# A change to a kernel

A Trainium2 kernel in raw Bass. Each change is traced through the code before it is run; then its result is given, and at the end why.

## The inputs

From the reference program:

~~~python
kernel_name = 'mk_gnn_resnorm_d2_gnn_r8_7a89f3'
~~~

The reference program's inputs, by name, type and shape:

~~~text
x: float32 [12500, 64]
src: int32 [400000]
dst: int32 [400000]
edge_attr_64: float32 [400000, 64]
L0_gnn_W_fc: float32 [128, 64]
L0_gnn_b_fc: float32 [64]
L0_gnn_W_res: float32 [64, 64]
L0_gnn_b_res: float32 [64]
L1_gnn_Wm1: float32 [64, 64]
L1_gnn_bm1: float32 [64]
L1_gnn_We1: float32 [64, 64]
L1_gnn_be1: float32 [64]
L1_gnn_Ws1: float32 [64, 64]
L1_gnn_bs1: float32 [64]
L1_gnn_Wm2: float32 [64, 64]
L1_gnn_bm2: float32 [64]
L1_gnn_We2: float32 [64, 64]
L1_gnn_be2: float32 [64]
L1_gnn_Ws2: float32 [64, 64]
L1_gnn_bs2: float32 [64]
~~~

## The kernel

This version passes the check below. Parts that the changes do not touch are left out, as marked.

~~~python
from contextlib import ExitStack
import concourse.bass as bass
from concourse import mybir
F32 = mybir.dt.float32
F16 = mybir.dt.float16
BF16 = mybir.dt.bfloat16
I32 = mybir.dt.int32
I16 = mybir.dt.int16
U8 = mybir.dt.uint8
ALU = mybir.AluOpType
ACT = mybir.ActivationFunctionType
ENG = mybir.EngineType
AX = mybir.AxisListType
P = 128
EPS = 1e-5
WD = 4
N_NODES, N_EDGES = 12500, 400000
BLOCKS = -(-N_NODES // P)
REGIONS = ((0, 1, 0), (2, 1, 1), (8, 2, 1), (30, 4, 1))
FIRST = ((8, 8), (24, 4), (32, 3), (192, 2))
END = 76
WITH = 38
WPB = P // WD
def runs():
    found, step = [], 0
    for n, (b, wd, k) in enumerate(REGIONS):
        end = REGIONS[n + 1][0] if n + 1 < len(REGIONS) else END
        node = b * P
        for nodes, deep in ((((end - b) * P, k),) if k else FIRST):
            found.append((node, wd, nodes // wd, deep, step))
            node += nodes
            step += nodes // wd * deep
        assert node == end * P
    return found, step
def regions():
    found, (all_runs, _) = [], runs()
    for n, (b, wd, k) in enumerate(REGIONS):
        end = REGIONS[n + 1][0] if n + 1 < len(REGIONS) else END
        inside = [run for run in all_runs if b * P <= run[0] < end * P]
        deeps = [max(run for run in inside if run[0] <= node)[3] for node in range(b * P, (b + 2) * P, WD)]
        found.append((b - REGIONS[0][0], end - b, wd, (deeps[0:WPB], deeps[WPB:2 * WPB]), inside[0][4]))
    return found
def step_constants():
    import numpy as np
    found, steps = runs()
    cols = -(-steps // P)
    first = np.full(cols * P, 1.0e6, np.float32)
    offset = np.zeros(cols * P, np.float32)
    for node, wd, windows, k, s0 in found:
        q = np.arange(windows * k)
        first[s0 + q] = node + q // k * wd
        offset[s0 + q] = q % k * P
    return np.ascontiguousarray(np.stack([first.reshape(cols, P).T, offset.reshape(cols, P).T], axis=1))
def gnn_program(nc, step_c, x, src, dst, edge_attr, W_fc, b_fc, W_res, b_res,
                Wm1, bm1, We1, be1, Ws1, bs1, Wm2, bm2, We2, be2, Ws2, bs2, out):
    N, D = x.shape
    E = src.shape[0]
    assert (N, E) == (N_NODES, N_EDGES)
    T = E // P
    FULL, REST = N // P, N % P
    NPAD = BLOCKS * P
    B0 = REGIONS[0][0]
    DB = END - B0
    ITERS = DB // 2
    D0, D1 = B0 * P, END * P
    REG, (RUNS, CSTEPS) = regions(), runs()
    BACK = max(k for _, _, _, k, _ in RUNS)
    CG = -(-CSTEPS // P)
    HIS = BLOCKS
    WIN = HIS * WD
    HALF = HIS // 2
    G, GW = 6, 8
    GI = WITH
    SG = -(-(T + BLOCKS - 1) // P)
    SPAD = SG * P
    BESIDE = 2 * GI * G
    LISTED = 1 + 2 * GI * (G + 1)
    ADDED = LISTED + 2 * (ITERS - GI)
    TP, TC = 125, T // 125
    EG = 5
    GROUPS = T // EG
    EB = 8
    LAG = 4
    ESTEPS = -(-(GROUPS + BLOCKS - 1) // EB) * EB
    ES = -(-(ESTEPS + 1) // P)
    NB = 7
    NITER = BLOCKS // NB
    F1 = D + 1
    FAR = 1.0e6
    FAR_E = 4.0e4
    NONE = 1000.0
    BITS, WIDE = 14, 1 << 14
    MID_S, MID_B = SPAD // 2, T // 2
    LOW, VC = 64, 2 * TC + 1
    CH = 512 // VC
    CW = CG * P
    spans_of = [(s0, (REG + [(0, 0, 0, 0, CW)])[n + 1][4], wd) for n, (_, _, wd, _, s0) in enumerate(REG)]
    PIECES = 16
    HB, RING = 4, 16
    AHEAD = RING - HB + 1
    at_once = lambda wd: HB if wd == WD else 2 * HB
    YW, YW0 = BLOCKS * 3 * D // 2, BLOCKS * 3 * F1 // 2
    RINGS = RING * (P + WIN) // 2
    UNION = max(2 * CW + RINGS, 3 * CW)
    PATH = ES * P + P
    SETS = SPAD // G
    STEPS = SETS * GW + ES * P
    MORE = (SETS - 2 * GI) // 2
    BG, BC = -(-SG // 4), -(-CG // 4)
    BE = -(-TC // 4)
    assert TP * TC == T and GROUPS * EG == T and BLOCKS % NB == 0
    assert 3 * CG >= 64 and 4 * CG >= BLOCKS
    assert UNION >= YW >= BLOCKS * D and G * F1 <= 512 and 0 < GI <= ITERS and all(b <= 2 * GI or b - n >= 2 * GI for n, b in ((r[1], r[0] + r[1]) for r in REG)) and B0 >= 0 and DB % 2 == 0 and WPB % HB == 0
    assert all(n % 2 == 0 and s0 % P == 0 and sum(d) * WD // wd % RING == 0 for _, n, wd, ds, s0 in REG for d in ds) and HIS % 2 == 0 and (SETS - SETS % 2) * G >= T + BLOCKS - 1
    ctx = ExitStack()
    with ctx:
        def sb(name, shape, dt=F32):
            return ctx.enter_context(nc.sbuf_tensor(name, shape, dt))
        def sem(name):
            return ctx.enter_context(nc.semaphore(name))
        def sems(name, n):
            return [sem(f"{name}{i}") for i in range(n)]
        x_pad = nc.dram_tensor("x_pad", [NPAD, D], F32).ap()
        x1_tab = nc.dram_tensor("x1_tab", [NPAD, D], F32).ap()
        y_tab = [nc.dram_tensor(f"y_tab{w}", [NPAD, 3 * w], BF16).ap() for w in (F1, D)]
        y_tab.append(y_tab[1])
        a_dram = [nc.dram_tensor(f"a_dram{j}", [ITERS, 2, P, HALF * P], F16).ap() for j in range(2)]
        both_dram = nc.dram_tensor("both_dram", [E], I32).ap()
        path_dram = nc.dram_tensor("path_dram", [PATH], I16).ap()
        steps_dram = nc.dram_tensor("steps_dram", [SPAD + ES * P], U8).ap()
        base_dram = nc.dram_tensor("base_dram", [ES * P], F32).ap()
        acc_all = sb("acc", [P, 2 + BLOCKS, F1])
        acc = acc_all[:, 2:2 + BLOCKS, :]
        feat, degree = acc[:, :, 0:D], acc[:, :, D:F1]
        early = sb("early", [P, YW0])
        msg = sb("msg", [P, 2 * G, 3 * F1], BF16)
        abuf = sb("abuf", [P, 2, HIS * P], F16)
        union = sb("union", [P, UNION])
        code_g = sb("code_g", [P, SPAD], F16)
        src_g = sb("src_g", [P, SPAD], I16)
        path = sb("path", [1, PATH], I16)
        steps = sb("steps", [1, GW + STEPS], U8)
        base_e = sb("base_e", [P, ES * P])
        rel_e = sb("rel_e", [P, EB, EG, 2], F16)
        ident = sb("ident", [P, P])
        lane16 = sb("lane16", [P, WIN], F16)
        lanef = sb("lanef", [P, P])
        epst = sb("epst", [P, 1])
        twofold = sb("twofold", [P, D])
        zpad = sb("zpad", [P - REST, D])
        idx = sb("idx", [P, 2 * G], I32)
        hot_g = sb("hot_g", [P, 2 * G, P], F16)
        part_d = sb("part_d", [P, 2, F1])
        step_no = sb("step_no", [P, SG])
        sc = sb("sc", [P, 2, CG])
        small = sb("small", [P, 19, CG])
        tiles = sb("tiles", [P, 10, TC + 1])
        pick_c = sb("pick_c", [P, VC], F16)
        pick_g = sb("pick_g", [P, 2 * TC + 2], F16)
        pick_e = sb("pick_e", [P, TC // EG + 1], F16)
        gidx = sb("gidx", [P, 3, CG], I32)
        rdeg = sb("rdeg", [P, BLOCKS])
        w_in = sb("w_in", [F1, 2, D])
        w_y0 = sb("w_y0", [P, 2, D])
        w_cat = sb("w_cat", [P, 2, 2, D])
        bme = sb("bme", [P, 2, 3, D])
        ps = ctx.enter_context(nc.psum_tensor("ps", [P, 8, 512], F32))
        af = abuf[:, :, :].rearrange("p a c -> p (a c)").bitcast(F32)
        accf = acc[:, :, :].rearrange("p b d -> p (b d)")
        easf = early[:, :]
        eas = early[:, 0:BLOCKS * D].rearrange("p (b d) -> p b d", d=D)
        smallf = small[:, :, :].rearrange("p a b -> p (a b)")
        code_h, code_l = union[:, 0:CW], union[:, CW:2 * CW]
        twice_h, twice_l = (t.bitcast(F16).rearrange("p (s u) -> p s u", u=2) for t in (code_h, code_l))
        hot_c = union[:, 2 * CW:2 * CW + RINGS].bitcast(F16).rearrange("p (s c) -> p s c", s=RING)
        y_of = [early[:, :], union[:, 0:YW], union[:, 0:YW]]
        width_of = [F1, D, D]
        yparts = [t.bitcast(BF16).rearrange("p (b c d) -> p b c d", c=3, d=w) for t, w in zip(y_of, width_of)]
        ycols = [t.bitcast(BF16).rearrange("p (b c) -> p b c", c=3 * w) for t, w in zip(y_of, width_of)]
        TW, HALO = TC * P, BACK * P
        dsts = af[0:TP, 0:HALO + TW].bitcast(I32)
        srcs = af[0:TP, HALO + TW:HALO + 2 * TW].bitcast(I32)
        rows_ct = af[:, HALO + 2 * TW:HALO + 2 * TW + CW].bitcast(I32)
        before_ct = af[:, HALO + 2 * TW:HALO + 2 * TW + CW]
        rows_g, rel_gf = af[:, 0:SPAD].bitcast(I32), af[:, SPAD:2 * SPAD]
        src_gf = af[:, 0:SPAD]
        tmp_c = union[:, 2 * CW:3 * CW]
        rows_c, dst_c = code_h.bitcast(I32), code_l.bitcast(I32)
        assert HALO + 2 * TW + CW <= HIS * P and 2 * SPAD <= HALO + 2 * TW and 2 * SPAD + CW <= HIS * P
        halves = lambda t, frm, n: t[0:TP, frm:frm + n // 2]
        dst16 = halves(union, 0, HALO + TW).bitcast(I16)
# ... lines 192 to 197 left out
        LATE = BLOCKS * D - SPAD // 2 - ES * P
        in_g = accf[:, LATE:LATE + SPAD // 2].bitcast(F16)
        above_e, in_e = (accf[:, LATE + SPAD // 2 + k * ES * P // 2:LATE + SPAD // 2 + (k + 1) * ES * P // 2].bitcast(F16)
                         for k in range(2))
        assert LATE >= 2 * SG * TC + ES * (TC // EG)
        found_c = accf[:, 0:CH * TC].rearrange("p (g c) -> p g c", c=TC)
        hit_g, lane_g = (accf[:, k * SG * TC:(k + 1) * SG * TC].rearrange("p (g c) -> p g c", c=TC) for k in range(2))
        hit_e = accf[:, 2 * SG * TC:2 * SG * TC + ES * (TC // EG)].rearrange("p (g c) -> p g c", c=TC // EG)
        sums = hot_g[:, :, :].rearrange("p s c -> p (s c)").bitcast(F32)
        earlier, ones_t = sums[0:TP, 0:TP], sums[0:TP, TP:TP + P]
        def c_ps(b):
            return ps[:, b, 0:CH * VC].rearrange("p (g v) -> p g v", v=VC)
        GP = 9
        def g_ps(b):
            return ps[:, (4, 5, 7)[b], 0:GP * (2 * TC + 2)].rearrange("p (g v) -> p g v", v=2 * TC + 2)
        e_ps = ps[:, 6, 64:64 + ES * (TC // EG + 1)].rearrange("p (g v) -> p g v", v=TC // EG + 1)
        assert CH * VC <= 512 and GP * (2 * TC + 2) <= 512 and 2 * GP < SG <= 3 * GP and CG <= 4 * CH and CW // 2 <= TW
        dst_e = easf[:, 0:EG * GROUPS].rearrange("p (g j) -> p g j", j=EG)
# ... lines 216 to 221 left out
        FB = 512 // D
        FOLDS = -(-BLOCKS // FB)
        U, XT = NB * D, NB * P
        used = [HIS * P // 2]
        def norm_tile(n, parts=P):
            used[0] += 2 * n
            assert used[0] <= HIS * P
            return [af[0:parts, used[0] - k * n:used[0] - (k - 1) * n] for k in (2, 1)]
        per_block = lambda tiles: [t.rearrange("p (b d) -> p b d", d=D) for t in tiles]
        x_tiles = [[af[:, 2 * SPAD + (2 * n + k) * XT:2 * SPAD + (2 * n + k + 1) * XT] for k in range(2)] for n in range(3)]
        assert 2 * SPAD + 6 * XT <= HIS * P
        x_pairs = [t.rearrange("p (b c) -> p b c", c=2 * D) for t in x_tiles[0]]
        x_turned_t = x_tiles[1]
# ... lines 235 to 247 left out
        trT = sb("trT", [64, P], I16)[:, :]
        trB = sb("trB", [64, P], U8)[:, :]
        trF = sb("trF", [64, P])[:, :]
        mu, root, rstd = (smallf[:, k * CG:k * CG + BLOCKS] for k in (0, 4, 8))
        s_const = sem("s_const")
        s_v = sem("s_v")
        s_zero = sem("s_zero")
        s_w = sem("s_w")
        s_sc = sem("s_sc")
# ... lines 257 to 266 left out
        s_path = sem("s_path")
        s_path_in = sem("s_path_in")
        e_in = sems("e_in", EB)
        e_rel = sems("e_rel", EB)
# ... lines 271 to 335 left out
        s_out = sem("s_out")
        block = ctx.enter_context(nc.Block())
        mark = {}
        HALVES = NITER // 2
        XITER = HALVES
        x_blocks = lambda i: slice(i * 2 * NB, (i + 1) * 2 * NB)
        assert NITER % 2 == 0
        blocks_of = lambda i: slice(i * NB, (i + 1) * NB)
        wide_nb = lambda t: t.unsqueeze(2).to_broadcast([P, NB, D])
        all_nb = lambda t: t.unsqueeze(1).to_broadcast([P, NB, D])
        def steps_upto(wd, deeps):
            each = [k * (WD // wd) for half in deeps for k in half]
            upto = [sum(each[:n]) for n in range(2 * WPB + 1)]
            return (upto[0:WPB + 1], upto[WPB:]), upto[2 * WPB]
        def turned_ps(h, rows):
            return ps[0:rows, 2 * h:2 * h + 2, :].rearrange("p k c -> p (k c)")[:, 0:XT]
        def x_product_ps(h):
            return ps[:, 4 + 2 * h:6 + 2 * h, :].rearrange("p k c -> p (k c)")[:, 0:2 * U].rearrange("p (b d) -> p b d", d=D)
        def product_ps(h, c):
            return ps[:, 4 + 2 * h:6 + 2 * h, :].rearrange("p k c -> p (k c)")[:, 0:2 * U]\
                .rearrange("p (b c d) -> p b c d", c=2, d=D)[:, :, c, :]
        def tile_ps(r, j, k):
            return ps[:, 6 + j, k * width_of[r]:(k + 1) * width_of[r]]
        def load(engine, frm, n, top):
            _, v = nc.values_load_multi_w_load_instructions(
                path[0:1, bass.ds(frm, n)], engines=(engine,), min_val=0, max_val=top,
                skip_runtime_bounds_check_because="clamped to this range when the path was made")
            return v
        def load_blocks(frm, n):
            words = steps[0:1, :].bitcast(I32)
            _, packed = nc.values_load_multi_w_load_instructions(
                words[0:1, bass.ds(frm, n // 4)], engines=(ENG.DVE,), min_val=0,
                max_val=(BLOCKS - 1) * 0x01010101,
                skip_runtime_bounds_check_because="four block numbers, each clamped when the path was made")
            return [nc.s_assert_within(b, 0, BLOCKS - 1, skip_runtime_bounds_check_because="one of the four block numbers")
                    for v in packed for b in (v & 0x7F, (v >> 8) & 0x7F, (v >> 16) & 0x7F, v >> 24)]
        def flat(v):
            return v.rearrange("p b d -> p (b d)")
        @block.vector
        def _(dve):
            V = nc.vector
            count = [0]
            def step(ins, name=None):
                count[0] += 1
                ins.then_inc(s_v, 1)
                dve.wait_ge(s_v, count[0])
                if name:
                    mark[name] = count[0]
            V.memset(steps[0:1, 0:GW + SETS * GW], 0).then_inc(s_zero, 1)
            V.memset(w_cat[:, :, :, :], 0.0).then_inc(s_zero, 1)
            V.memset(w_y0[:, :, :], 0.0).then_inc(s_zero, 1)
            dve.sem_inc(e_add, EB)
            for free in [*d_red, *b_red, *(y for z in gred for y in z), *s_add]:
                dve.sem_inc(free, 1)
            dve.wait_ge(s_const, CONSTS)
            by_step = lambda t: t.rearrange("p (g e) -> p g e", e=P)
            over = lambda t, n, m=P: t.unsqueeze(2).to_broadcast([P, n, m])
            lane0 = step_no[0:TP, 0:1]
            quad, node, blast, bfirst, spans, upto, upper = (tiles[0:TP, k, :] for k in range(7))
            quad_i, blast_i, bfirst_i = (tiles[0:TP, k, :].bitcast(I32) for k in range(7, 10))
            step_q = small[:, 1, 0:SG]
            tail = tiles[0:TP, 5, TC:TC + 1]
            step(V.memset(dsts[0:1, 0:HALO], -1000))
            step(V.tensor_scalar(earlier, lanef[0:TP, 0:TP], lane0, None, ALU.is_gt))
            step(V.memset(ones_t, 1.0))
            step(V.tensor_scalar(step_q, step_no[:, :], -float(MID_S), None, ALU.add))
            step(V.tensor_scalar(upper[:, 0:1], lane0, float(TP - 1), float(WIDE), ALU.is_ge, ALU.mult))
            dve.wait_ge(stored[0], 16)
            dve.wait_ge(stored[1], 16)
            ends = dsts.rearrange("p (t e) -> p t e", e=P)[:, HALO // P - 1:HALO // P + TC, P - 1]
            starts = dsts.rearrange("p (t e) -> p t e", e=P)[:, HALO // P:HALO // P + TC, 0]
            step(V.tensor_copy(quad, ends))
            step(V.tensor_single_scalar(quad_i, ends, LOW.bit_length() - 1, op=ALU.arith_shift_right))
            step(V.tensor_copy(pick_c[0:TP, 0:TC], quad_i[:, 1:TC + 1]))
            step(V.tensor_single_scalar(quad_i, ends, LOW - 1, op=ALU.bitwise_and))
            step(V.tensor_copy(pick_c[0:TP, TC:2 * TC], quad_i[:, 1:TC + 1]))
            step(V.tensor_copy(pick_c[0:TP, 2 * TC:VC], lane0))
            step(V.tensor_tensor(upper[:, 1:2], quad[:, TC:TC + 1], upper[:, 0:1], ALU.add))
            dve.wait_ge(s_row, 1 + len(RUNS))
            step(V.tensor_scalar(above_c[0:TP, :], first_c[0:TP, :], upper[:, 1:2], None, ALU.is_gt))
            step(V.tensor_scalar(in_c[0:TP, :], first_c[0:TP, :], quad[:, 0:1], None, ALU.is_gt))
            step(V.tensor_tensor(in_c[0:TP, :], in_c[0:TP, :], above_c[0:TP, :], ALU.subtract), "in_c")
            step(V.tensor_copy(dst16, dsts))
            dve.wait_ge(s_sc, 16)
            dve.wait_ge(s_pick, 1)
            for b in range(-(-CG // CH)):
                cols = slice(b * CH, min(b * CH + CH, CG))
                n = cols.stop - cols.start
                at, last = c_ps(b)[:, 0:n, :], found_c[:, 0:n, :]
                step(V.tensor_scalar(last, at[:, :, 0:TC], float(LOW), None, ALU.mult))
                step(V.tensor_tensor(last, last, at[:, :, TC:2 * TC], ALU.add))
                step(V.tensor_tensor(last, last, over(sc[:, 0, cols], n, TC), ALU.is_lt))
                step(V.tensor_reduce(small[:, 5, cols], last, AX.X, ALU.add))
                step(V.scalar_tensor_tensor(small[:, 6, cols], at[:, :, 2 * TC], float(TC), small[:, 5, cols],
                                            ALU.mult, ALU.add))
            step(V.tensor_scalar(small[:, 6, :], small[:, 6, :], float(T - 1), None, ALU.min))
            step(V.tensor_copy(gidx[:, 1, :], small[:, 6, :]), "c_tile")
# ... lines 433 to 468 left out
            n_more = smallf[:, 15 * CG:15 * CG + 1]
            step(V.tensor_scalar(n_more, ps[:, 6, 1:2], float(GW - 1 - BESIDE), 0.0, ALU.add, ALU.max))
            step(V.tensor_copy(gidx[:, 0, 0:1], n_more))
            step(V.tensor_single_scalar(gidx[:, 0, 0:1], gidx[:, 0, 0:1], GW.bit_length() - 1,
                                        op=ALU.arith_shift_right))
            step(V.tensor_copy(n_more, gidx[:, 0, 0:1]))
# ... lines 475 to 486 left out
            GE = TC // EG
# ... lines 488 to 493 left out
            step(V.tensor_tensor(upper[:, 1:2], quad[:, GE:GE + 1], upper[:, 0:1], ALU.add))
            step(V.tensor_scalar(above_e[0:TP, :], step_g[0:TP, 0:ES * P], upper[:, 1:2], None, ALU.is_gt))
            step(V.tensor_scalar(in_e[0:TP, :], step_g[0:TP, 0:ES * P], quad[:, 0:1], None, ALU.is_gt))
            step(V.tensor_tensor(in_e[0:TP, :], in_e[0:TP, :], above_e[0:TP, :], ALU.subtract), "in_e")
            tile_n, blk_n, past_n, base_n, hit_n = (small[:, k, 0:SG] for k in range(7, 12))
# ... lines 499 to 514 left out
            step(V.scalar_tensor_tensor(base_n, blk_n, float(P), past_n, ALU.mult, ALU.add))
            e_left, e_grp, e_blk, e_base, e_hit = (small[:, k, 0:ES] for k in (2, 3, 4, 5, 12))
            dve.wait_ge(s_pick, 4)
            step(V.tensor_tensor(hit_e, e_ps[:, :, 0:GE], over(step_q[:, 0:ES], ES, GE), ALU.is_lt))
            step(V.tensor_reduce(e_hit, hit_e, AX.X, ALU.add))
            step(V.scalar_tensor_tensor(e_left, e_ps[:, :, GE], float(GE), e_hit, ALU.mult, ALU.add))
            step(V.tensor_scalar(e_grp, e_left, float(GROUPS - 1), None, ALU.min))
            step(V.tensor_tensor(e_blk, step_no[:, 0:ES], e_left, ALU.subtract))
            step(V.tensor_scalar(e_blk, e_blk, float(BLOCKS - 1), None, ALU.min))
            step(V.tensor_scalar(e_base, e_left, float(GROUPS), -FAR_E, ALU.is_ge, ALU.mult))
# ... lines 525 to 571 left out
            step(V.tensor_tensor(w_in[0:D, 1, :], w_in[0:D, 1, :], ident[0:D, 0:D], ALU.add))
            dve.wait_ge(s_path_in, 64)
            dve.wait_ge(s_zero, 3)
            dve.wait_ge(s_clear, 2)
            step(V.memset(part_d[:, :, :], 0.0), "prepared")
            for r in range(3):
# ... lines 578 to 630 left out
                def g_mark(it, j):
                    dve.wait_ge(gsum[r][j], it + 1)
                    V.tensor_tensor(hot_g[:, j * G:(j + 1) * G, :],
                                    code_g[:, bass.ds((it * 2 + j) * G, G)].unsqueeze(2).to_broadcast([P, G, P]),
                                    lane16[:, 0:P].unsqueeze(1).to_broadcast([P, G, P]), ALU.is_equal)\
                        .then_inc(marked[r][j], 1)
                def g_add(it, j, before):
                    bs = load_blocks((it * 2 + j + 1) * (GW // 4), GW)
                    dve.wait_ge(gsum[r][j], it + 2)
                    for k in range(G):
                        to = acc[:, bass.ds(bs[k], 1), 0:width_of[r]]
                        V.tensor_tensor(to, to, tile_ps(r, j, k).unsqueeze(1), ALU.add).then_inc(s_add[r], 1)
                        dve.wait_ge(s_add[r], before + (k + 1))
                    dve.sem_inc(gred[r][j], 1)
                def pairs(to, codes, which, width):
                    n = to.shape[1]
                    lanes = lane16[:, 0:width].rearrange("p (c u) -> p c u", u=2)
                    return V.tensor_tensor(to.rearrange("p s (c u) -> p s c u", u=2),
                                           lanes.unsqueeze(1).to_broadcast([P, n, width // 2, 2]),
                                           codes[:, which, :].unsqueeze(2).to_broadcast([P, n, width // 2, 2]),
                                           ALU.is_equal)
                if r == 0:
                    step(V.memset(ps[:, 4, :], 0.0))
                    step(V.memset(ps[:, 7, :], 0.0), "zeros")
                    for b0, blocks, wd, deeps, s0 in REG:
                        upto, pair = steps_upto(wd, deeps)
                        many = at_once(wd)
                        with dve.Fori(0, blocks // 2) as i:
                            for j in range(2):
# ... lines 660 to 662 left out
                                for q in range(upto[j][0], upto[j][WPB]):
# ... lines 664 to 674 left out
                                    if part == 0:
                                        dve.wait_ge(b_used[j], it + (1 + j))
                                        if b0 < 2 * GI:
                                            bs = load_blocks((it * 2 + j) * (GW // 4), GW)
                                            dve.wait_ge(gsum[0][1 - j], it + (1 + j))
                                        V.tensor_reduce(part_d[:, j, :],
# ... lines 681 to 686 left out
                                    else:
                                        k = part - 2
                                        dve.wait_ge(s_add[0], before + (k + 1))
                                        if k < G:
                                            to = flat(acc[:, bass.ds(bs[k], 1), :])
                                            V.tensor_tensor(to, to, tile_ps(0, 1 - j, k), ALU.add)\
                                                .then_inc(s_add[0], 1)
# ... lines 694 to 697 left out
                    for j in range(2):
                        dve.wait_ge(b_used[j], ITERS + 1 + j)
                        V.tensor_reduce(part_d[:, j, :], ps[:, 4 + j, 0:3 * F1].rearrange("p (c d) -> p d c", c=3),
                                        AX.X, ALU.add).then_inc(b_red[j], 1)
                        dve.wait_ge(b_red[j], ITERS + 2)
                        to = acc[:, END - 2 + j, :]
                        V.tensor_tensor(to, to, part_d[:, j, :], ALU.add).then_inc(s_add[0], 1)
                        dve.wait_ge(s_add[0], ADDED + G + 1 + j)
                    for j in range(2):
                        dve.wait_ge(stored[j], 16 * (ITERS + 1))
                if r:
                    for first, end in ((0, GI), (GI, ITERS))[0:1 + (GI < ITERS)]:
                        with dve.Fori(0, end - first) as i:
                            for j in range(2):
                                if first == 0:
                                    g_mark(i, j)
                                dve.wait_ge(a_used[j][1], i + (first + 2 + (r - 1) * ITERS))
                                V.tensor_reduce(part_d[:, j, 0:D],
                                                ps[:, 4 + j, 0:3 * D].rearrange("p (c d) -> p d c", c=3),
                                                AX.X, ALU.add).then_inc(d_red[j], 1)
                                dve.wait_ge(d_red[j], i + (first + 2 + (r - 1) * ITERS))
                                to = feat[:, bass.ds(i * 2 + (first * 2 + B0 + j), 1), :]
                                V.tensor_tensor(to, to, part_d[:, j:j + 1, 0:D], ALU.add).then_inc(s_add[r], 1)
                                if first == 0:
                                    before = i * (2 * (G + 1)) + (1 + j * (G + 1))
                                    dve.wait_ge(s_add[r], before + 1)
                                    g_add(i, j, before + 1)
                                else:
                                    dve.wait_ge(s_add[r], i * 2 + (LISTED + j + 1))
                more = load(ENG.DVE, PATH - P, 1, MORE)[0]
                with dve.If(more > 0):
                    with dve.Fori(0, more) as i:
                        for j in range(2):
                            g_mark(i + GI, j)
                            g_add(i + GI, j, i * (2 * G) + (ADDED + (0 if r else G + 2) + j * G))
                dve.sem_inc(round_done, 1)
                if r:
                    continue
                step(V.memset(sums_e[:, 0:HALF, :], 0.0))
                dve.wait_ge(s_lde, 16)
                step(V.tensor_copy(dst_rows, dst_rows.bitcast(I32)), "dst_e")
                dve.wait_ge(s_pc, 1 + 2 * BG + 2 * BC + BE)
                step(V.tensor_tensor(twofold[:, :], ident[:, 0:D], ident[:, D:P], ALU.add))
                dve.wait_ge(e_zero, 1)
                for free in [*e_mark, *e_hot]:
                    dve.sem_inc(free, 1)
                step(V.memset(ps[:, EB - LAG:EB, 0:P], 0.0), "zeros_e")
                with dve.Fori(0, ESTEPS // EB) as i:
                    bs = load_blocks(i * (EB // 4) + (SETS * GW + GW - LAG) // 4, EB)
                    for h in range(EB):
                        if h % 2 == 0:
                            dve.wait_ge(e_hot[h // 2], i + 1)
                        dve.wait_ge(e_rel[h], i + 1)
                        marks = V.tensor_tensor(mark_e[:, h, :, :].rearrange("p j (c u) -> p j c u", u=2),
                                                lane16[:, 0:P].rearrange("p (c u) -> p c u", u=2).unsqueeze(1)
                                                .to_broadcast([P, EG, P // 2, 2]),
                                                rel_e[:, h, :, :].unsqueeze(2).to_broadcast([P, EG, P // 2, 2]),
                                                ALU.is_equal)
                        if h % 2:
                            marks.then_inc(e_mark[h // 2], 1)
                        b = (h - LAG) % EB
                        dve.wait_ge(e_mm[b], i + (2 if h >= LAG else 1))
                        dve.wait_ge(e_add, i * EB + (h + EB))
                        to = flat(sums_e[:, bass.ds(bs[h], 1), :])
                        V.tensor_tensor(to, to, ps[:, b, 0:P], ALU.add).then_inc(e_add, 1)
                last = load_blocks((SETS * GW + ESTEPS + GW - LAG) // 4, LAG)
                for k in range(LAG):
                    dve.wait_ge(e_mm[EB - LAG + k], ESTEPS // EB + 1)
                    dve.wait_ge(e_add, ESTEPS + k + EB)
                    to = flat(sums_e[:, bass.ds(last[k], 1), :])
                    V.tensor_tensor(to, to, ps[:, EB - LAG + k, 0:P], ALU.add).then_inc(e_add, 1)
                dve.wait_ge(e_add, ESTEPS + LAG + EB)
                step(V.tensor_scalar(rdeg[:, :], acc[:, :, D], 1.0, None, ALU.max))
                step(V.reciprocal(rdeg[:, :], rdeg[:, :]))
                dve.wait_ge(e_out, FOLDS)
                dve.sem_inc(round_done, 1)
            fin = [0]
            def last_step(ins):
                fin[0] += 1
                ins.then_inc(s_fin, 1)
                dve.wait_ge(s_fin, fin[0])
            squares = union[:, 0:BLOCKS * D].rearrange("p (b d) -> p b d", d=D)
            wide = lambda t: t.unsqueeze(2).to_broadcast([P, BLOCKS, D])
            last_step(V.tensor_reduce(mu, feat, AX.X, ALU.add))
            last_step(V.tensor_scalar(mu, mu, 1.0 / D, None, ALU.mult))
            last_step(V.tensor_tensor(feat, feat, wide(mu), ALU.subtract))
            last_step(V.tensor_tensor(squares, feat, feat, ALU.mult))
            last_step(V.tensor_reduce(mu, squares, AX.X, ALU.add))
            dve.wait_ge(s_root, 1)
            last_step(V.reciprocal(root, root))
            last_step(V.tensor_tensor(feat, feat, wide(root), ALU.mult))
        jobs = [(mark["path"], [(regs, 64, P, trT)])]
        for frm, name, to, cols in ((accf, "code_l", twice_h, CG), (tmp_c, "code_l", twice_l, CG),
                                    (rel_gf, "rel_g", code_g, SG), (src_gf, "src_g", src_g, SG)):
            for g0 in range(0, cols, 4):
                jobs.append((mark[name], [(frm[:, g * P:(g + 1) * P], P, P, to[:, g * P:(g + 1) * P, ...])
                                          for g in range(g0, min(g0 + 4, cols))]))
        e_src = dst_rows.rearrange("p (a q j) -> p a j q", a=TC // EG, j=EG)
        e_dst = dst_e.rearrange("p (q a) j -> p a j q", a=TC // EG)
        pieces = [(e_src[:, a, j, :], P, TP, e_dst[:, a, j, :]) for a in range(TC // EG) for j in range(EG)]
        for g0 in range(0, len(pieces), 4):
            jobs.append((mark["dst_e"], pieces[g0:g0 + 4]))
        assert len(jobs) == 1 + 2 * BG + 2 * BC + BE
        @block.tensor
        def _(pe):
            for free in [*e_mm, *b_used, *(y for z in a_used for y in z), *(y for z in gsum for y in z)]:
                pe.sem_inc(free, 1)
            pe.sem_inc(stepped, AHEAD)
            pe.wait_ge(s_const, CONSTS)
            def prepare(first, end):
                for n in range(first, end):
                    ready, items = jobs[n]
                    pe.wait_ge(s_v, ready)
                    if n >= 4:
                        pe.wait_ge(s_pc, n - 3)
                    for c, (frm, m, k, _) in enumerate(items):
                        last = pe.transpose(ps[0:m, n % 4, c * P:c * P + k], frm, ident[0:k, 0:k])
                    last.then_inc(s_pt, 1)
# ... lines 816 to 828 left out
            pe.wait_ge(s_v, mark["in_e"])
            for g in range(ES):
                last = nc.tensor.matmul(e_ps[:, g, :], in_e[0:TP, g * P:(g + 1) * P], pick_e[0:TP, :],
                                        start=True, stop=True)
            last.then_inc(s_pick, 1)
            def turn(rows, h, width):
                for b in range(NB):
                    last = pe.transpose(turned_ps(h, width)[:, b * P:(b + 1) * P], rows[:, b, :], ident[:, :])
                return last
            def both(h, b):
                return ps[:, 4 + 2 * h + b // 4, b % 4 * 2 * D:(b % 4 + 1) * 2 * D]
# ... lines 840 to 857 left out
            for r in range(3):
# ... lines 859 to 900 left out
                def g_multiply(it, j):
                    pe.wait_ge(marked[r][j], it + 1)
                    pe.wait_ge(gathered[r][j], (it + 1) * (16 * G))
                    pe.wait_ge(gred[r][j], it + (1 if r else 1 + j))
                    for k in range(G):
                        s = j * G + k
                        for c in range(3):
                            last = nc.tensor.matmul(tile_ps(r, j, k), hot_g[:, s, :],
                                                    msg[:, s, c * width_of[r]:(c + 1) * width_of[r]],
                                                    start=c == 0, stop=c == 2)
                    last.then_inc(gsum[r][j], 1)
                def dense(buffer, bank, h0, h1):
                    for hi in range(h0, h1):
                        last = nc.tensor.matmul(ps[:, bank, 0:3 * width_of[r]], abuf[:, buffer, hi * P:(hi + 1) * P],
                                                ycols[r][:, hi, :], start=hi == 0, stop=hi == HIS - 1)
                    return last
# ... lines 917 to 966 left out
                if r == 0:
                    prepare(len(jobs) - BE, len(jobs))
                    pe.wait_ge(s_pc, len(jobs))
                    pe.wait_ge(s_v, mark["zeros_e"])
                    with pe.Fori(0, ESTEPS // EB) as i:
                        for h in range(EB):
                            pe.wait_ge(e_in[h], i * 16 + 16)
                            pe.wait_ge(e_hot[h // 2], i + 2)
                            pe.wait_ge(e_add, i * EB + (h + LAG + 1))
                            for j in range(EG):
                                half = (j + h) % 2 * D
                                last = nc.tensor.matmul(ps[half:half + D, h, 0:P], feats[:, h, j * D:(j + 1) * D],
                                                        hot_e[:, h, j, :], start=j < 2, stop=j >= EG - 2)
                            last.then_inc(e_mm[h], 1)
                    pe.wait_ge(e_add, ESTEPS + LAG + EB)
                    for n in range(FOLDS):
                        if n >= 4:
# ... lines 984 to 989 left out
        def _(pool):
# ... lines 991 to 1001 left out
            for frm, wd, n, k, s0 in RUNS:
                pool.iota(first_c[:, s0:s0 + n * k].rearrange("p (w k) -> p w k", k=k), [[wd, n], [0, k]],
                          base=frm, channel_multiplier=0).then_inc(s_row, 1)
            pool.iota(step_g[:, :], [[1, SPAD]], base=-MID_S, channel_multiplier=0,
                      allow_small_or_imprecise_dtypes=True).then_inc(s_const, 1)
            pool.wait_ge(s_const, 2)
# ... lines 1008 to 1011 left out
            def fetch(rows, table, which, cols, done):
                for g in range(cols):
                    pool.indirect_dma_start(rows[:, g * P:(g + 1) * P], None, table, bass.IndirectOffsetOnAxis(
                        ap=gidx[:, which, g:g + 1], axis=0)).then_inc(done, 16)
# ... lines 1016 to 1022 left out
            LEFT = 2 * (2 * SPAD) - HIS * P
# ... lines 1024 to 1027 left out
            for r in range(3):
# ... lines 1029 to 1055 left out
                def g_fetch(it, j, spread=False):
                    pool.wait_ge(staged[r][j], it + 1)
                    pool.sem_inc(claimed, 1)
                    for k in range(G):
                        if spread and k == G // 2:
                            pool.wait_ge(a_used[1 - j][0], it + (1 + (r - 1) * ITERS + j))
                            pool.sem_inc(claimed, 1)
                        s = j * G + k
                        pool.indirect_dma_start(msg[:, s, 0:3 * width_of[r]], None, y_tab[r], bass.IndirectOffsetOnAxis(
                            ap=idx[:, s:s + 1], axis=0)).then_inc(gathered[r][j], 16)
# ... lines 1066 to 1073 left out
                if r == 0:
                    pool.wait_ge(round_done, 1)
                    pool.memset(sums_e[:, HALF:HIS, :], 0.0).then_inc(e_zero, 1)
                    pool.wait_ge(s_v, mark["zeros_e"])
                    with pool.Fori(0, ESTEPS // EB) as i:
                        grp = load(ENG.Pool, i * EB, EB, GROUPS - 1)
                        for h in range(EB):
# ... lines 1081 to 1088 left out
        def _(act):
            A = nc.scalar
# ... lines 1091 to 1120 left out
            for r in range(3):
# ... lines 1122 to 1163 left out
                def g_stage(it, j):
                    act.wait_ge(gsum[r][j], it + 1)
                    A.activation(idx[:, j * G:(j + 1) * G], src_g[:, bass.ds((it * 2 + j) * G, G)], ACT.Copy)\
                        .then_inc(staged[r][j], 1)
# ... lines 1168 to 1193 left out
                if r == 0:
                    prepare(len(jobs) - BE, len(jobs))
                    act.wait_ge(s_v, mark["zeros_e"])
                    with act.Fori(0, ESTEPS // EB) as i:
                        for h in range(0, EB, 2):
                            act.wait_ge(e_mark[h // 2], i + 2)
# ... lines 1200 to 1211 left out
        def _(sp):
# ... lines 1213 to 1215 left out
            sp.dma_start(sc[:, :, :], step_c).then_inc(s_sc, 16)
            sp.dma_start(srcs, src.rearrange("(p c) -> p c", p=TP)).then_inc(s_src, 16)
            row = lambda a: a.rearrange("(a n) -> a n", a=1)
            loads = [(w_in[0:D, 0, :], W_fc[0:D, :]), (w_in[0:D, 1, :], W_res),
                     (w_in[D:F1, 0, :], row(b_fc)), (w_in[D:F1, 1, :], row(b_res)), (w_y0[0:D, 0, :], W_fc[D:2 * D, :]), (w_y0[D:P, 1, :], W_fc[D:2 * D, :])]
            for c, (wm, we, s_, bm, be, bs) in enumerate(((Wm1, We1, Ws1, bm1, be1, bs1),
                                                          (Wm2, We2, Ws2, bm2, be2, bs2))):
                loads += [(w_cat[0:D, c, 0, :], wm), (w_cat[D:P, c, 1, :], we), (w_cat[0:D, c, 1, :], s_),
                          (bme[:, c, 2, :], row(bs).to_broadcast([P, D])), (bme[:, c, 0, :], row(bm).to_broadcast([P, D])),
                          (bme[:, c, 1, :], row(be).to_broadcast([P, D]))]
            assert len(loads) == LOADS
            sp.wait_ge(s_zero, 3)
            for to, frm in loads:
                sp.dma_start(to, frm).then_inc(s_w, 16)
            sp.dma_start(x_pad[0:N, :], x).then_inc(s_xpad, 16)
            sp.wait_ge(s_const, 1)
            sp.dma_start(x_pad[N:NPAD, :], zpad[:, :]).then_inc(s_xpad, 16)
            sp.wait_ge(s_v, mark["both"])
            sp.dma_start(both_dram.rearrange("(p c) -> p c", p=TP), srcs).then_inc(s_both, 16)
            x_rows = x_pad.rearrange("(b p) d -> p b d", p=P)
            y0_rows = y_tab[0].rearrange("(b p) c -> p b c", p=P)
            sp.wait_ge(s_xpad, 32)
            sp.wait_ge(s_both, 16)
            sp.wait_ge(s_v, mark["c_idx"])
            for i in range(-2, XITER):
                if i + 2 < XITER:
                    h = i % 2
                    if i >= 0:
                        sp.wait_ge(x_turn, i + 1)
                    sp.dma_start(x_pairs[h].rearrange("p b (u d) -> p (b u) d", u=2),
                                 x_rows[:, x_blocks(i + 2), :]).then_inc(x_in[h], 16)
                if i >= 1:
                    sp.wait_ge(x_low, i)
                    sp.dma_start(y0_rows[:, x_blocks(i - 1), :], ycols[0][:, x_blocks(i - 1), :]).then_inc(y_st, 16)
            sp.wait_ge(x_low, XITER)
            sp.dma_start(y0_rows[:, x_blocks(XITER - 1), :], ycols[0][:, x_blocks(XITER - 1), :]).then_inc(y_st, 16)
            sp.wait_ge(s_pc, 1)
            for frm, to, cols in ((0, 0, SG), (40, SPAD, ES)):
                sp.dma_start(steps_dram[to:to + cols * P].rearrange("(g p) -> g p", p=P), trB[frm:frm + cols, :])\
                  .then_inc(s_path, 16)
            for frm, to, cols in ((32, 0, ES), (56, PATH - P, 1)):
                sp.dma_start(path_dram[to:to + cols * P].rearrange("(g p) -> g p", p=P), trT[frm:frm + cols, :])\
                  .then_inc(s_path, 16)
            sp.dma_start(base_dram.rearrange("(g p) -> g p", p=P), trF[48:48 + ES, :]).then_inc(s_path, 16)
            sp.wait_ge(s_path, 80)
            sp.dma_start(path[:, :], row(path_dram)).then_inc(s_path_in, 16)
            sp.dma_start(steps[:, GW:GW + SETS * GW].rearrange("a (s e) -> a s e", e=GW)[:, :, 0:G],
                         row(steps_dram[0:SETS * G]).rearrange("a (s e) -> a s e", e=G)).then_inc(s_path_in, 16)
            sp.dma_start(steps[:, GW + SETS * GW:GW + STEPS], row(steps_dram[SPAD:SPAD + ES * P])).then_inc(s_path_in, 16)
            sp.dma_start(base_e[:, :], row(base_dram).to_broadcast([P, ES * P])).then_inc(s_path_in, 16)
            for r in range(3):
                if r:
                    sp.wait_ge(round_done, r + 1)
                else:
                    sp.wait_ge(s_v, mark["prepared"])
                rows = (x_pad, x_pad, x1_tab)[r].rearrange("(b p) d -> p b d", p=P)
                x1_rows = x1_tab.rearrange("(b p) d -> p b d", p=P)
                y_rows = y_tab[r].rearrange("(b p) c -> p b c", p=P)
                if r == 1:
                    for i in range(NITER):
                        if i >= 2:
                            sp.wait_ge(a_turn, i - 1)
                        sp.dma_start(nrows[i % 2], rows[:, blocks_of(i), :]).then_inc(n_in[i % 2], 16)
                if r == 2:
                    for h in range(2):
                        sp.wait_ge(x1_st[h], 16 * HALVES)
                def a_load(it, j, u):
                    sp.wait_ge(a_used[j][u], it + (1 + (r - 1) * ITERS))
                    sp.sem_inc(sp_turn, 1)
                    sp.dma_start(abuf[:, j, u * HALF * P:(u + 1) * HALF * P],
                                 a_dram[j][bass.ds(it, 1), u, :, :].rearrange("b p c -> p (b c)"))\
                      .then_inc(a_in[j][u], 16)
                for i in range(-2, NITER) if r else ():
                    k = (r - 1) * NITER + i
                    if i == 0:
                        sp.wait_ge(a_rstd, 1)
                        a_load(0, 0, 0)
                    if i + 2 < NITER:
                        h = i % 2
                        if r == 1:
                            sp.wait_ge(b_feat, i + 3)
                            sp.dma_start(x1_rows[:, blocks_of(i + 2), :], pair_b[h][:, :, 0:D]).then_inc(x1_st[h], 16)
                        else:
                            if i >= 0 and r == 2:
                                sp.wait_ge(b_bias, NITER + i + 1)
                            sp.dma_start(nrows[h], rows[:, blocks_of(i + 2), :]).then_inc(n_in[h], 16)
                    if i >= 0:
                        sp.wait_ge(b_low, k + 1)
                        sp.dma_start(y_rows[:, blocks_of(i), :], ycols[r][:, blocks_of(i), :]).then_inc(y_st, 16)
                sp.wait_ge(ready, r + 1)
                if r == 0:
                    for b0, blocks, _, _, _ in REG:
                        with sp.Fori(0, blocks // 2) as i:
                            for j in range(2):
                                sp.wait_ge(evacd, i * (2 * WPB) + ((b0 + j + 1) * WPB + 3))
                                sp.sem_inc(sp_turn, 1)
                                sp.dma_start(a_dram[j][bass.ds(i + b0 // 2, 1), :, :, :]
# ... lines 1313 to 1315 left out
                    sp.dma_start(dst_rows.bitcast(I32), dst.rearrange("(p c) -> p c", p=TP)).then_inc(s_lde, 16)
                    sp.wait_ge(s_path_in, 64)
                    sp.wait_ge(s_pc, len(jobs))
                    ea = edge_attr.rearrange("(g p j) d -> g p (j d)", p=P, j=EG)
                    with sp.Fori(0, ESTEPS // EB) as i:
                        grp = load(ENG.SP, i * EB, EB, GROUPS - 1)
                        for h in range(EB):
# ... lines 1323 to 1338 left out
CONSTS = 8
LOADS = 18
_INS = ['x', 'src', 'dst', 'edge_attr_64', 'L0_gnn_W_fc', 'L0_gnn_b_fc', 'L0_gnn_W_res', 'L0_gnn_b_res',
        'L1_gnn_Wm1', 'L1_gnn_bm1', 'L1_gnn_We1', 'L1_gnn_be1', 'L1_gnn_Ws1', 'L1_gnn_bs1',
        'L1_gnn_Wm2', 'L1_gnn_bm2', 'L1_gnn_We2', 'L1_gnn_be2', 'L1_gnn_Ws2', 'L1_gnn_bs2']
_OUTS = [((12500, 64), 'float32')]
def kernel(**inputs):
# ... lines 1346 to 1353 left out
    for name, a in arrays.items():
        args.append(nc.dram_tensor(name, a.shape, _mybir.dt.from_np(a.dtype), kind="ExternalInput").ap())
    for i, (shape, dtype) in enumerate(_OUTS):
        dt = _mybir.dt.from_np(_np.dtype(dtype))
        args.append(nc.dram_tensor(f"out_{i}_dram", shape, dt, kind="ExternalOutput").ap())
# ... lines 1359 to 1362 left out
~~~

## The check

Each version is built for the chip and then run in the instruction-level simulator with its race detector on. The run must end, and the outputs must be finite and agree with the reference within bounds. A version can fail by a data race, a semaphore race, a deadlock, NaN or inf, wrong values, a read of memory that it has not written, or a refusal by the build. The simulator fills memory that was never written with NaN and refuses most reads of bytes that still belong to an earlier tile. The race detector takes semaphore waits and drains, with what follows from them, as order. Queue order serves between TensorE's matmuls and transposes, except in the row-tile case below; on another engine it does not order a compute instruction's write after an earlier compute instruction's read, whatever the distance. It also counts as data races, when nothing orders them, two engines on one PSUM bank and 32-partition quadrant, reads included; two matmuls from different row tiles of one tiling mode into one bank and quadrant; and two Pool instructions in which different Q7 cores both read or both write the same 16 partitions, the cores being counted from each operand's start partition. A wait on an engine's compute instruction covers its earlier compute instructions. Most reads of SBUF or PSUM bytes last written under another tensor's name are refused, padding included.

## Change 1, to the kernel above

~~~diff
--- before.py
+++ after.py
@@ -80,7 +80,8 @@
     EG = 5
     GROUPS = T // EG
     EB = 8
-    LAG = 4
+    LAG = 6
+    EDGE0 = LAG % 4
     ESTEPS = -(-(GROUPS + BLOCKS - 1) // EB) * EB
     ES = -(-(ESTEPS + 1) // P)
     NB = 7
@@ -139,7 +140,7 @@
         code_g = sb("code_g", [P, SPAD], F16)
         src_g = sb("src_g", [P, SPAD], I16)
         path = sb("path", [1, PATH], I16)
-        steps = sb("steps", [1, GW + STEPS], U8)
+        steps = sb("steps", [1, GW + STEPS + 4], U8)
         base_e = sb("base_e", [P, ES * P])
         rel_e = sb("rel_e", [P, EB, EG, 2], F16)
         ident = sb("ident", [P, P])
@@ -381,7 +382,7 @@
                 dve.wait_ge(s_v, count[0])
                 if name:
                     mark[name] = count[0]
-            V.memset(steps[0:1, 0:GW + SETS * GW], 0).then_inc(s_zero, 1)
+            V.memset(steps[0:1, 0:GW + SETS * GW + EDGE0], 0).then_inc(s_zero, 1)
             V.memset(w_cat[:, :, :, :], 0.0).then_inc(s_zero, 1)
             V.memset(w_y0[:, :, :], 0.0).then_inc(s_zero, 1)
             dve.sem_inc(e_add, EB)
@@ -743,7 +744,7 @@
                     dve.sem_inc(free, 1)
                 step(V.memset(ps[:, EB - LAG:EB, 0:P], 0.0), "zeros_e")
                 with dve.Fori(0, ESTEPS // EB) as i:
-                    bs = load_blocks(i * (EB // 4) + (SETS * GW + GW - LAG) // 4, EB)
+                    bs = load_blocks(i * (EB // 4) + (SETS * GW + GW + EDGE0 - LAG) // 4, EB)
                     for h in range(EB):
                         if h % 2 == 0:
                             dve.wait_ge(e_hot[h // 2], i + 1)
@@ -760,7 +761,7 @@
                         dve.wait_ge(e_add, i * EB + (h + EB))
                         to = flat(sums_e[:, bass.ds(bs[h], 1), :])
                         V.tensor_tensor(to, to, ps[:, b, 0:P], ALU.add).then_inc(e_add, 1)
-                last = load_blocks((SETS * GW + ESTEPS + GW - LAG) // 4, LAG)
+                last = load_blocks((SETS * GW + ESTEPS + GW + EDGE0 - LAG) // 4, EB)
                 for k in range(LAG):
                     dve.wait_ge(e_mm[EB - LAG + k], ESTEPS // EB + 1)
                     dve.wait_ge(e_add, ESTEPS + k + EB)
@@ -1261,7 +1262,7 @@
             sp.dma_start(path[:, :], row(path_dram)).then_inc(s_path_in, 16)
             sp.dma_start(steps[:, GW:GW + SETS * GW].rearrange("a (s e) -> a s e", e=GW)[:, :, 0:G],
                          row(steps_dram[0:SETS * G]).rearrange("a (s e) -> a s e", e=G)).then_inc(s_path_in, 16)
-            sp.dma_start(steps[:, GW + SETS * GW:GW + STEPS], row(steps_dram[SPAD:SPAD + ES * P])).then_inc(s_path_in, 16)
+            sp.dma_start(steps[:, GW + SETS * GW + EDGE0:GW + STEPS + EDGE0], row(steps_dram[SPAD:SPAD + ES * P])).then_inc(s_path_in, 16)
             sp.dma_start(base_e[:, :], row(base_dram).to_broadcast([P, ES * P])).then_inc(s_path_in, 16)
             for r in range(3):
                 if r:
~~~

### Trace

1. The hunks in order.
 - `LAG` 4→6, new `EDGE0 = LAG % 4` = 2. Unchanged lines that follow `LAG`: the `zeros_e` memset, `b = (h - LAG) % EB`, the `e_mm` and `e_add` thresholds on DVE and PE, and the tail loop.
 - `steps` grows by 4 bytes.
 - The zero memset of `steps` covers 2 more bytes.
 - The loop's `load_blocks` start gains `EDGE0`.
 - The tail `load_blocks` start gains `EDGE0`, and its count goes from `LAG` to `EB`.
 - The SP DMA of the edge block list into `steps` moves up 2 bytes.

2. Constants. T = 3125, GROUPS = 625, BLOCKS = 98. 625+97 = 722 rounds up to ESTEPS = 728, which is 91 trips of 8. ES = ceil(729/128) = 6, so the edge list has 768 bytes. SG = 26, SPAD = 3328, SETS = 554, SETS*GW = 4432, STEPS = 5200. `steps` is now 5212 bytes, a multiple of 4, so `steps[0:1, :].bitcast(I32)` still divides evenly (1303 words).

3. Space. The growth is 4 bytes per partition. The printed tensors sum to about 210,300 bytes: union 52,224, abuf 50,176, early 38,220, acc 26,000, the rest smaller. About 208 KiB, 212,992 bytes, is usable. In bytes, `steps` goes from 5208 to 5212; rounded to 32, both are 5216. Some declarations may lie in lines left out, but 4 bytes is unlikely to decide the matter.

4. Layout of `steps`. The memset zeroes bytes 0..4441. The set DMA writes 8+8s+k for k = 0..5; its last set writes 4432..4437. The edge DMA writes 8+4432+2 = 4442 up to 5209. Its source `[SPAD:SPAD+ES*P]` has 768 bytes, as does its destination. The dtype is U8, which the Trainium skill allows to start anywhere. The two DMAs do not overlap each other. Both follow SP's `wait_ge(s_zero, 3)`, so the memset is ordered before them.

5. Loop index. Edge step m sits at byte 4442+m. Loop position m must consume step m-6, at byte 4436+m. The load's word start is (4432+8+2-6)//4 = 4436/4 = 1109 exactly, plus 2 per trip. Trip 0 reads 4436..4443: bs[0..5] are steps -6..-1, bs[6], bs[7] are steps 0 and 1. Trip 45 starts at 4796, step 354, and 45*8-6 = 354. Trip 90 starts at 5156, step 714, as 720-6 requires.

6. Are the bytes of steps -6..-1 zero? Bytes 4436 and 4437 are overwritten by the set DMA with entries 4 and 5 of set 553, so they hold real block numbers. The others, 4438..4441, are memset zeros. Does that add anything wrong? Positions 0..5 add from banks (0-6)%8 = 2 up to 7, and `V.memset(ps[:, EB - LAG:EB, 0:P], 0.0)` now zeroes exactly banks 2..7. Zero is added to a valid block, so the sums are unchanged. Packed bytes of at most 97 also keep each word under `(BLOCKS - 1) * 0x01010101`.

7. Tail load. The start is (4432+728+8+2-6)//4 = 5164/4 = 1291. `last[k]` is byte 5164+k, step 722+k: for k = 0..5 these are steps 722..727, the six outstanding. EB = 8 also reads steps 728 and 729, at bytes up to 5171, below 5210 and written by the DMA. `e_blk` is clamped to 97, so the unused values stay in range. Bytes 5210 and 5211 are never written, and no printed load reaches them. Two words give eight values, the same shape as the other calls.

8. Banks 2 and 3 are newly touched by the memset. `prepare` transposes into `n % 4`, so the last seven jobs use them, and ACT evacuates them. Can the memset run beside those? DVE waits `s_pc` at `1 + 2 * BG + 2 * BC + BE`, which the assert equates with `len(jobs)`, earlier in the same queue. `s_pc` counts the evacuations; `prepare` on ACT is partly left out, but PE's own `pe.wait_ge(s_pc, n - 3)` before reusing a bank shows its meaning. Earlier ACT and PE work is covered by that wait, and PE's loop starts only after `mark["zeros_e"]`. Banks 2 and 3 are therefore quiet.

9. PE threshold. `e_add` starts at 8 and becomes 9+m after DVE position m. PE step n reuses the bank of step n-8, which position n-2 consumes, giving n+7. The wait is `i * EB + (h + LAG + 1)` = n+7. Step 0 needs 7 and step 1 needs 8, both met by the initial 8; these use banks 0 and 1, which DVE does not read before step output exists. Step 2 needs 9, reached after DVE reads zeroed bank 2. At the end, step 727 needs 734, position 725's value, before bank 7 is rewritten. PE writes and DVE reads of a bank are thus ordered.

10. DVE threshold. For h = 0..5, b = h+2 and `e_mm[b]` must reach i+1, the previous trip's matmul or the initial increment. For h = 6, 7, b = 0, 1 and i+2 is this trip's matmul. Trip 0, h = 6 waits for PE step 0; trip 1, h = 0 waits for `e_mm[2]` = 2, PE step 2. Every add reads after its own matmul.

11. Could the shifted lag deadlock? DVE position m waits for PE step m-6, which needs `e_add` m+1, given by position m-8. It also needs the hot rows of that step's pair, whose marks end at or before position m-5. At m = 6, step 0 needs pair 0, marked at positions 0 and 1. No cycle. ACT's and SP's bodies in this loop are partly left out, but ACT's printed condition on `e_mark` does not depend on `LAG`.

12. Tail. k = 0..5 wait `e_mm[2+k]` at 92; PE gives 1+91 = 92. `e_add` waits are 736+k, met in turn. The last value is 736+6 = 742, which is `ESTEPS + LAG + EB` on both DVE and PE, so the folds start after all PSUM reads.

13. Weighing. The riskiest new access is the zeroing of banks 2 and 3, closed by the `s_pc` wait before it; next is the 2-byte shift of the block list, which matches in memset, DMA and both loads. The remaining doubt is in lines left out. The forecast is that the version passes.

Verdict before the run: it passes the check (chance of passing: 90 in 100).

### Result

The version passed the check. It also gave the right result on a Trainium2 chip.

## Why change 1 passed

A near version read memory that it had not written, or went out of bounds:

~~~text
RuntimeError: Attempt to read data for sbuf tensor steps (id: 14) accessed memory that's partially uninitialized
~~~

From that version to this one:

~~~diff
--- before.py
+++ after.py
@@ -383,5 +383,5 @@
                 if name:
                     mark[name] = count[0]
-            V.memset(steps[0:1, 0:GW + SETS * GW], 0).then_inc(s_zero, 1)
+            V.memset(steps[0:1, 0:GW + SETS * GW + EDGE0], 0).then_inc(s_zero, 1)
             V.memset(w_cat[:, :, :, :], 0.0).then_inc(s_zero, 1)
             V.memset(w_y0[:, :, :], 0.0).then_inc(s_zero, 1)
~~~

The easiest place to break is the first edge load. SETS = 554 and GW = 8, so `load_blocks(i * (EB // 4) + (SETS * GW + GW + EDGE0 - LAG) // 4, EB)` starts trip 0 at byte 4436 and reads words 1109 and 1110, bytes 4436 to 4443.

The edge list now starts at `GW + SETS * GW + EDGE0` = 4442, and the set DMA's last bytes are 4432 to 4437. Bytes 4438 to 4441 therefore have only the memset as writer. Widened by `EDGE0`, it covers 0 to 4441 and closes the gap. SP's `wait_ge(s_zero, 3)` orders it before both DMAs, and DVE's `wait_ge(s_path_in, 64)` orders those before the load.

In the near version the memset stops at 4439. Bytes 4440 and 4441 have no writer while 4442 and 4443 do, which fits "partially uninitialized" on `steps`. The message names no load; word 1110 of trip 0 is the likely one. The deciding rule, that every byte such a load reads must have been written, is the checker's; the byte positions come from the code.

In the original kernel the memset's last byte was 4439 and the edge DMA began at 4440, so no gap existed.

Bytes 4436 and 4437 hold real block numbers, harmless because banks 2 to 7 are zeroed before the first adds.

The trace in hindsight. The forecast was right. Steps 4 to 6 decided it: the memset's end at 4441, the DMA's start at 4442 and the first load at 4436 leave no unwritten byte, the very gap on which the near version failed. 

Steps 8 and 11 leaned on left-out lines, in ACT's `prepare` and in the ACT and SP loops. Step 3's total also depended on declarations that might not be printed. The result settles these doubts for this version: it built, its race check was clean and it ended. The chip also gave the right result.

To carry over. When a packed byte list is shifted to keep word loads aligned, recount the writers of every byte in the first and last words loaded, and move the end of the zero fill by the same number of bytes as the list's start.
